# A change to a kernel

A Trainium2 kernel in raw Bass. Each change is traced through the code before it is run; then its result is given, and at the end why.

## The inputs

From the reference program:

~~~python
kernel_name = 'mk_decoder_postln_d1_seqx_r4_22a567'
~~~

The reference program's inputs, by name, type and shape:

~~~text
x: float32 [4, 512, 512]
itok_BxS_13_99985: int32 [4, 512]
ctx_2048: float32 [4, 512, 512]
L0_attn_w_attn: float32 [512, 1536]
L0_attn_b_attn: float32 [1536]
L0_attn_w_proj: float32 [512, 512]
L0_attn_b_proj: float32 [512]
L0_ffn_Wr: float32 [512, 8]
L0_ffn_Wg: float32 [8, 512, 352]
L0_ffn_Wu: float32 [8, 512, 352]
L0_ffn_Wd: float32 [8, 352, 512]
L0_ffn_Sg: float32 [512, 1408]
L0_ffn_Su: float32 [512, 1408]
L0_ffn_Sd: float32 [1408, 512]
L0_ffn_Wsg: float32 [512, 1]
~~~

## The kernel

This version passes the check below. Parts that the changes do not touch are left out, as marked.

~~~python
from contextlib import ExitStack
import numpy as np
import concourse.bass as bass
from concourse import mybir
F32 = mybir.dt.float32
F32R = mybir.dt.float32r
F16 = mybir.dt.float16
BF16 = mybir.dt.bfloat16
I32 = mybir.dt.int32
U32 = mybir.dt.uint32
ALU = mybir.AluOpType
ACT = mybir.ActivationFunctionType
AX = mybir.AxisListType.X
P = 128
# ... lines 15 to 20 stand in the diff
    def spread(slots, extra):
        out, taken = [], 0
        for n, s in enumerate(slots):
            out += s
            upto = len(extra) * (n + 1) // len(slots)
            out += extra[taken:upto]
            taken = upto
        return out
    steps = []
    for i in range(QT):
        steps += [("XT", 0, i)]
    steps += product("Q", 0) + product("K", 0) + [("RT1",)]
    steps += product("V", 0, 0) + [("CNT",), ("RT2", 0)] + product("V", 0, 1) + product("V", 0, 2)
    steps += spread([[("P1", 0, u)] for u in range(10)], product("Q", 1) + product("K", 1) + product("V", 0, 3))
    order = (0, 1, 3, 2)
    left = []
    for s in range(NG):
        b, at = s // 4, s % 4
        fill, early, soon = [], [], []
        if at == 0 and b:
            for i in range(QT):
                fill += product("V", b, i)
        if at == 1:
            turn = [("XT", b + 1, i) for i in range(QT)] if b + 1 < B else []
            out = [product("PR", b - 1, i) for i in range(QT)] if b else [[]] * QT
            fill += (out[0] + out[1] + out[2] + turn[2:] + out[3]) if b else []
            early = turn[:2]
            soon = [] if b else turn[2:]
            if b:
                fill += [("LN1", b - 1, i) for i in range(QT)]
        if s == NG - 2:
            fill += [("CW", n) for n in range(5)]
        if s == NG - 1:
            fill += [("CW", n) for n in range(5, 9)]
        head = product("Q", s + 2) + product("K", s + 2) if s + 2 < NG else []
# ... lines 56 to 71 stand in the diff
                    for i in (2 * n, 2 * n + 1):
                        steps += [("LN2", b - 1, i), ("ST", b - 1, i)]
                if s == NG - 1:
                    steps += [("ZB", b, n)]
                if n == 1 and at == 3 and b and b < B - 1:
                    steps += [("LZ", b)]
            p1, p2 = p1[4:], p2[4:]
        p2 = [x for pair in zip(p1, p2) for x in pair] + p2[len(p1):]
        keep = 0 if len(fill) > 4 or s == NG - 1 else 3
        left = p2[len(p2) - keep:]
        p2 = p2[:len(p2) - keep]
        slots = []
        for m, one in enumerate(p2):
            one = [one] + norm[m:m + 1] + soon[m:m + 1]
            if m in (6, 9) and s == 0:
                one += [("RT2", 1 + m // 9)]
            slots += [one]
        slots[-1] += norm[len(p2):]
        steps += spread(slots, fill)
        if s:
            steps += [("YH", s - 1)]
        if s == NG - 2:
            steps += [("LZ", B - 1)]
        elif at == 2 and b:
            for i in range(QT):
                steps += [("LN2", b - 1, i), ("ST", b - 1, i)]
        if at == 3 and b < B - 1:
            steps += [("ZB", b, i) for i in range(QT)]
    b = B - 1
    steps += [("DR",)] + [("PV", NG - 1, j) for j in order] + [("NH", 0), ("CW", 9), ("NH", 1)]
# ... lines 102 to 108 left out
def attention_phase(nc, sems, acc, store, ident, powm, xs_in, pos, table, x, w_attn, b_attn, w_proj, b_proj, tokens, ctx_w, sorted_x1, sorted_x2):
    B, T, C = x.shape
    H, D = 16, 32
    KC = C // P
    QT = T // P
    G = H // 4
    NG = B * G
    SCALE = float(D) ** -0.5
    AUX = 3 * D
    UNITS = 10
    STACK = 16 * 24
    E = ctx_w.shape[0]
    NT = B * QT
    NS = table.shape[2]
    steps = attention_steps(B, QT, NG)
    SHARED = ("XT", "Q", "K", "V", "PR", "M", "CW", "CNT")
    PARTS = ("Q", "K", "V", "PR")
    bank_of, use_of, uses = {}, {}, [0, 0]
    for s in steps:
        if s[0] in SHARED and (s[0] not in PARTS or s[-1] == 0):
            key = s[:-1] if s[0] in PARTS else s
            n = sum(uses) % 2
            bank_of[key], use_of[key] = n, uses[n]
            uses[n] += 1
    hi_order = {}
# ... lines 134 to 139 stand in the diff
        return s[0] not in PARTS or s[-1] == 2
    def key_of(s):
        return s[:-1] if s[0] in PARTS else s
    def s_segments(u):
        if u < 4:
            return [(3, u, 0)]
        if u < 8:
            return [(2, u - 4, 0), (0, u - 4, 3 * P)]
        return [(1, 2 * (u - 8), 0), (1, 2 * (u - 8) + 1, 2 * P)]
    def e_segments(u):
        if u < 4:
            return [(0, u, 0)]
        if u < 8:
            return [(1, u - 4, 0), (3, u - 4, 3 * P)]
        return [(2, 2 * (u - 8), 0), (2, 2 * (u - 8) + 1, 2 * P)]
    E_AT = {}
    for u in range(UNITS):
        for j, i, c0 in e_segments(u):
            E_AT[j, i] = (u, c0)
    with ExitStack() as ctx:
        def sb(name, shape, dt):
            return ctx.enter_context(nc.sbuf_tensor(f"attn_{name}", shape, dt))
        def sem(name):
            return sems.enter_context(nc.semaphore(f"attn_{name}"))
        WN, XN = KC * 3 * C, KC * T
# ... lines 165 to 172 left out
        ch_hi = sb("ch_hi", [P, 2, T], F32R)
        ch_lo = sb("ch_lo", [P, 2, T], F32R)
        qS = [sb(f"qS{s}", [P, 4, T], F32R) for s in range(3)]
        kS = [sb(f"kS{s}", [P, 4, T], F32R) for s in range(3)]
        p_f, v_f, y_f, flip = acc[:, 0:UNITS, :], acc[:, UNITS:UNITS + QT, :], acc[:, 14, :], acc[:, 15, :]
        yT_hi = sb("yT_hi", [P, G, T], F32R)
        yT_lo = sb("yT_lo", [P, G, T], F32R)
# ... lines 180 to 183 left out
        ones = sb("ones", [P, D], F32)
        onehot = sb("onehot", [P, 4], F32)
        mask = sb("mask", [P, T], F32)
        zero = sb("zero", [P, C], F32)
        rowmax = sb("rowmax", [P, 2, QT, 4], F32)
        rsum = sb("rsum", [P, T // D], F32)
# ... lines 190 to 209 left out
        psS = ctx.enter_context(nc.psum_tensor("psS", [P, 2, 512], F32))
        psE = ctx.enter_context(nc.psum_tensor("psE", [P, 2, 512], F32))
        psO = ctx.enter_context(nc.psum_tensor("psO", [P, 512], F32))
        psN = ctx.enter_context(nc.psum_tensor("psN", [P, 512], F32))
        psT = ctx.enter_context(nc.psum_tensor("psT", [P, 2, 512], F32))
        raw = [p_f[:, 0:4, :], p_f[:, 4:8, :], v_f]
# ... lines 216 to 221 left out
        tid_in = sem("tid_in")
        route = sem("route")
        sel_done = sem("sel_done")
        pos_done = sem("pos_done")
        w_in = [sem(f"w_in{n}") for n in range(4)]
        wp_in = sem("wp_in")
        z_rest_in = sem("z_rest_in")
        w_hi_done = sem("w_hi_done")
        w_lo_done = sem("w_lo_done")
        bqk_in = sem("bqk_in")
        bias_in = sem("bias_in")
        cw_in = [sem("cw_in2"), sem("cw_in3")]
        x_ready = [sem("x_ready0"), sem("x_ready1")]
        z_in = sem("z_in")
        x0_in = [sem("x0_in0"), sem("x0_in1"), z_rest_in, z_rest_in]
        zb_done = sem("zb_done")
        sh_full = [sem("sh_full0"), sem("sh_full1")]
        sh_free = [sem("sh_free0"), sem("sh_free1")]
        hi_done = sem("hi_done")
        stack_in = sem("stack_in")
        s_full = sem("s_full")
        max_done = sem("max_done")
        e_full = sem("e_full")
# ... lines 245 to 250 stand in the diff
        yl_done = sem("yl_done")
        zsum_done = sem("zsum_done")
        stats_done = sem("stats_done")
        mv_done = sem("mv_done")
        veps_done = sem("veps_done")
        rstd_done = sem("rstd_done")
        x1_done = sem("x1_done")
        x1_out = sem("x1_out")
        cw_rows = [x_in[:, 0, :], x_in[:, 1, :], zero[:], bv[:]]
        def cw_landed(n):
            return (x_ready[n % 4], 16 * (2 * (B - 1) + 1 + n // 4)) if n % 4 < 2 else (cw_in[n % 4 - 2], 16 * (n // 4 + 1))
        block = ctx.enter_context(nc.Block())
        @block.sync
        def _(sp):
            def load_x(b, i):
                if b > 1:
                    was = ("XT", b - 1, i + 2)
                    sp.wait_ge(sh_full[bank_of[was]], use_of[was] + 1)
                sp.dma_start(x_in[:, i % 2, :], x[b, i * P:(i + 1) * P, :]).then_inc(x_ready[i % 2], 16)
            for n in range(2):
                sp.dma_start(raw[0][:, 2 * n:2 * n + 2, :], w_attn[2 * n * P:(2 * n + 2) * P, 0:C].rearrange("(k p) n -> p k n", p=P)).then_inc(w_in[n], 16)
            for i in range(2):
                sp.dma_start(z[:, i, :], x[0, i * P:(i + 1) * P, :]).then_inc(x0_in[i], 16)
# ... lines 274 to 281 left out
            sp.dma_start(p_f[:, 0:4, :], w_proj.rearrange("(k p) n -> p k n", p=P)).then_inc(wp_in, 16)
            pieces = [(rows, done, n, min(n + 3, rows.shape[0] // P))
                      for rows, done in ((sorted_x1, clear1_done), (sorted_x2, clear2_done))
                      for n in range(0, rows.shape[0] // P, 3)]
            n_clear1, n_clear2 = (sum(piece[1] is done for piece in pieces) for done in (clear1_done, clear2_done))
            def clear():
                rows, done, lo, hi = pieces.pop(0)
                sp.dma_start(rows[lo * P:hi * P, :].rearrange("(n p) c -> p n c", p=P),
                             zero[:].unsqueeze(1).broadcast_to([P, hi - lo, C])).then_inc(done, 16)
            def load_cw(n):
# ... lines 292 to 294 left out
                elif n == 3:
                    was = ("V", B - 1, QT - 1)
                    sp.wait_ge(sh_free[bank_of[was]], use_of[was] + 1)
                else:
                    was = ("XT", B - 1, n + 2) if n < 2 else ("CW", n - 4)
# ... lines 300 to 302 left out
            for s in steps:
                if s[0] in ("Q", "K") and s[-1] == 2:
                    qk, g = "QK".index(s[0]), s[1]
                    sp.wait_ge(sh_free[bank_of[s[:2]]], use_of[s[:2]] + 1)
                    if g >= 3 and qk == 0:
                        sp.wait_ge(e_full, UNITS * (g - 2))
# ... lines 309 to 312 left out
                    for r, part in enumerate(parts):
                        for i in range(4):
                            if (qk, g, r) == (1, 2, 1):
                                continue
                            sp.dma_start(dst[r * D:(r + 1) * D, i, :].bitcast(F32),
                                         part[i * D:(i + 1) * D, qk, :].bitcast(F32)).then_inc(stack_in, 16)
                    if qk == 1 and g % 4 == 2 and 1 < g // 4 + 1 < B:
                        load_x(g // 4 + 1, 0)
                        load_x(g // 4 + 1, 1)
                    if (qk, g) == (1, NG - 1):
                        for n in range(4):
                            load_cw(n)
                    if g >= 3 and qk == 1:
                        for _ in range(min(4, len(pieces))):
# ... lines 327 to 329 left out
            sp.wait_ge(x1_out, 16 * QT * B)
# ... lines 331 to 333 left out
        def _(pool):
# ... lines 335 to 341 left out
            pool.memset(ones[:], 1.0).then_inc(consts_ready, 1)
            pool.memset(powm[:], -0.5).then_inc(consts_ready, 1)
            pool.wait_ge(zero_ready, 3)
            pool.affine_select(out=mask[:, 3 * P:T], in_=mask[:, 3 * P:T], compare_op=ALU.is_ge, fill=BELOW_ALL, base=0,
# ... lines 346 to 349 left out
            pool.memset(all_ones[:], 1.0).then_inc(consts_ready, 1)
            pool.iota(iota128, pattern=[[P, NT]], base=0, channel_multiplier=0,
                      allow_small_or_imprecise_dtypes=True).then_inc(consts_ready, 1)
            pool.iota(iota_s, pattern=[[1, NS]], base=0, channel_multiplier=0,
                      allow_small_or_imprecise_dtypes=True).then_inc(consts_ready, 1)
            pool.wait_ge(zero_ready, 5)
            pool.affine_select(out=below[:], in_=below[:], compare_op=ALU.is_gt, fill=0.0, base=0,
                               pattern=[[1, P]], channel_multiplier=-1).then_inc(consts_ready, 1)
            drop = pool.to_reg(0.0)
            pool.wait_ge(consts_ready, 8)
            for n, part in enumerate(kS):
                if n:
                    pool.wait_ge(onehot_done, n)
                pool.tensor_copy(part[AUX:AUX + 4, :, :],
                                 onehot[AUX:AUX + 4, :].unsqueeze(2).broadcast_to([4, 4, T])).then_inc(onehot_done, 1)
            pool.wait_ge(onehot_done, 3)
            for s in steps:
                kind = s[0]
                if kind == "P2":
                    G_, u = s[1:]
                    n = G_ * UNITS + u
                    pool.wait_ge(exp_done, n + 1)
                    blocks = p_f[:, u, :].rearrange("p (a n) -> p a n", n=P)
# ... lines 373 to 378 stand in the diff
                    pool.tensor_tensor(yT_lo[:, g % 4, :], y_f, yT_hi[:, g % 4, :].bitcast(F32), ALU.subtract).then_inc(yl_done, 1)
                elif kind == "ZB":
                    b, i = s[1:]
                    if b == 0:
                        pool.wait_ge(bias_in, 32)
                        pool.wait_ge(x0_in[i], 16)
                        pool.wait_ge(sh_full[bank_of["XT", 0, i]], use_of["XT", 0, i] + 1)
                    else:
                        pool.wait_ge(z_in, 16 * b)
                    pool.tensor_tensor(z[:, i, :], z[:, i, :], bp[:], ALU.add).then_inc(zb_done, 1)
                elif kind == "LN1":
                    b, i = s[1:]
                    if b == 0 and i == 0:
                        pool.wait_ge(consts_ready, 4)
                    pool.wait_ge(veps_done, b * QT + i + 1)
                    pool.tensor_tensor(rstd[:, i:i + 1], veps[:, i:i + 1], powm[:, i:i + 1], ALU.pow).then_inc(rstd_done, 1)
                elif kind == "ST":
                    b, i = s[1:]
                    if b == 0 and i == 0:
                        pool.wait_ge(pos_done, 1)
                        pool.wait_ge(clear1_done, 16 * -(-sorted_x1.shape[0] // (3 * P)))
                    pool.wait_ge(x1_done, b * QT + i + 1)
                    t = b * QT + i
# ... lines 402 to 405 left out
                elif kind == "LZ":
# ... lines 407 to 410 left out
        def _(pe):
            pe.wait_ge(ident_done, 1)
            for _ in range(24):
                pe.transpose(psO[:, 0:P], ident[:], ident[:])
# ... lines 415 to 423 left out
            def product(s, lhs, rhs):
                out = take(s)
                a, c = ((0, 0), (1, 0), (0, 1))[s[-1]]
                for k in range(KC):
                    last = pe.matmul(out, lhs[a](k), rhs[c](k), start=(s[-1] == 0 and k == 0), stop=(s[-1] == 2 and k == KC - 1))
                give(s, last)
            for s in steps:
                kind = s[0]
                if kind == "XT":
# ... lines 433 to 439 left out
                    for k in range(KC):
                        last = pe.transpose(out[:, k * P:(k + 1) * P], rows[:, k * P:(k + 1) * P], ident[:])
                    give(s, last)
                elif kind == "CW":
# ... lines 444 to 446 left out
                    for c in range(KC):
                        last = pe.transpose(out[:, c * P:(c + 1) * P], cw_rows[n % 4][:, c * P:(c + 1) * P], ident[:])
                    give(s, last)
# ... lines 450 to 472 left out
                elif kind == "PR":
                    b, i = s[1:3]
                    t0 = i * P
                    if (b, i, s[-1]) == (B - 1, QT // 2, 0):
                        pe.wait_ge(yl_done, 4 * B + 1)
# ... lines 478 to 483 left out
                elif kind == "P1":
                    g, u = s[1:]
                    n = g * UNITS + u
# ... lines 487 to 491 left out
                    for t, i, c0 in s_segments(u):
                        last = pe.matmul(psS[:, n % 2, c0:c0 + (t + 1) * P], q[0:AUX, i, t * P:(t + 1) * P],
                                         k[0:AUX, i, 0:(t + 1) * P], start=True, stop=True)
                    last.then_inc(s_full, 1)
                elif kind == "M":
                    g = s[1]
                    out = take(s)
                    pe.wait_ge(max_done, UNITS * (g + 1))
                    for t in range(QT):
                        last = pe.transpose(out[0:4, t * P:(t + 1) * P], rowmax[:, g % 2, t, :], ident[:])
                    give(s, last)
                elif kind == "P2":
                    g, u = s[1:]
                    n = g * UNITS + u
                    if u == 0:
                        pe.wait_ge(sh_free[bank_of["M", g]], use_of["M", g] + 1)
                        if g < 3:
                            pe.wait_ge(onehot_done, g + 1)
                    if n >= 2:
                        pe.wait_ge(exp_done, n - 1)
                    q, k = qS[g % 3], kS[g % 3]
                    for j, i, c0 in e_segments(u):
                        last = pe.matmul(psE[:, n % 2, c0:c0 + (QT - j) * P], k[0:AUX + 4, i, j * P:(j + 1) * P],
                                         q[0:AUX + 4, i, j * P:T], start=True, stop=True)
                    last.then_inc(e_full, 1)
                elif kind == "PV":
                    g, j = s[1:]
                    if j != 3:
                        pe.wait_ge(mask_done, UNITS * g + (4, 8, 10)[j])
                    if j == 0:
                        if g == 0:
                            pe.wait_ge(consts_ready, 4)
                        if g:
                            pe.wait_ge(norm_done, g)
# ... lines 526 to 536 stand in the diff
            act.dma_start(bqk[:], b_attn[0:2 * C].rearrange("(c p) -> p c", p=P),
                          allow_slow_non_contiguous=True).then_inc(bqk_in, 16)
            act.dma_start(tid[:], tokens.rearrange("(t p) -> p t", p=P), allow_slow_non_contiguous=True).then_inc(tid_in, 16)
            for s in steps:
                kind = s[0]
                if s == ("XT", 0, 0):
                    for n in range(2):
                        act.wait_ge(w_in[n], 16)
                        act.copy(w_hi[:, 2 * n:2 * n + 2, 0:C], raw[0][:, 2 * n:2 * n + 2, :]).then_inc(w_hi_done, 1)
                if s == ("Q", 0, 0):
                    for n in (1, 2):
                        act.wait_ge(w_in[n + 1], 16)
                        act.copy(w_hi[:, :, n * C:(n + 1) * C], raw[n]).then_inc(w_hi_done, 1)
                    act.wait_ge(bqk_in, 16)
                if kind == "XT":
                    i = s[2]
                    act.wait_ge(sh_full[bank_of[s]], use_of[s] + 1)
                    act.copy(xT_hi[:, :, i * P:(i + 1) * P], psT[:, bank_of[s], :].rearrange("p (k t) -> p k t", k=KC)).then_inc(hi_done, 1)
                    if s[1] and i < 2:
                        act.dma_start(x_in[:, i, :], x[s[1], (i + 2) * P:(i + 3) * P, :]).then_inc(x_ready[i], 16)
                elif kind == "CW":
                    e, k = s[1] // KC, s[1] % KC
                    act.wait_ge(sh_full[bank_of[s]], use_of[s] + 1)
                    act.copy(cw_hi[:, e, :, k * P:(k + 1) * P],
                             psT[:, bank_of[s], :].rearrange("p (c n) -> p c n", c=KC)).then_inc(hi_done, 1)
                elif kind in ("Q", "K") and s[-1] == 2:
# ... lines 563 to 567 left out
                    act.activation(ch_hi[:, qk, :], psT[:, bank_of[s[:2]], :], ACT.Identity,
                                   bias=bqk[:, qk * G + g % 4:qk * G + g % 4 + 1]).then_inc(hi_done, 1)
                    if qk == 1 and g < 3:
                        if g < 2:
                            act.wait_ge(hi_done, hi_order[s[:2]] + 1)
                        for r in (0, 2) if g < 2 else ():
                            for i in range(4):
                                act.dma_start(kS[g % 3][r * D:(r + 1) * D, i, :].bitcast(F32),
                                              ch_hi[i * D:(i + 1) * D, 1, :].bitcast(F32)).then_inc(stack_in, 16)
                        act.wait_ge(sh_free[bank_of[s[:2]]], use_of[s[:2]] + 1)
                        for i in range(4):
                            act.dma_start(kS[g % 3][D:2 * D, i, :].bitcast(F32),
                                          ch_lo[i * D:(i + 1) * D, 1, :].bitcast(F32)).then_inc(stack_in, 16)
                    if s == ("K", 0, 2):
                        act.wait_ge(wp_in, 16)
                        act.copy(wp_hi[:], p_f[:, 0:4, :]).then_inc(w_hi_done, 1)
                elif kind == "M":
                    act.wait_ge(sh_full[bank_of[s]], use_of[s] + 1)
                    act.mul(qS[s[1] % 3][AUX:AUX + 4, :, :], psT[0:4, bank_of[s], :].unsqueeze(1).broadcast_to([4, 4, T]),
                            -1.0).then_inc(sh_free[bank_of[s]], 1)
                elif kind == "P2":
                    g, u = s[1:]
                    n = g * UNITS + u
# ... lines 591 to 598 stand in the diff
                    act.wait_ge(norm_done, g + 1)
                    if g % 4 == 0 and g:
                        was = ("PR", g // 4 - 1, QT - 1)
                        act.wait_ge(sh_full[bank_of[was]], use_of[was] + 1)
                    act.copy(yT_hi[:, g % 4, :], y_f).then_inc(yh_done, 1)
                elif kind == "NH":
                    g, at = NG - 1, slice(s[1] * T // 2, (s[1] + 1) * T // 2)
                    act.wait_ge(norm_done, g + s[1] + 1)
                    act.copy(yT_hi[:, g % 4, at], y_f[:, at]).then_inc(yh_done, 1)
        @block.vector
        def _(dve):
            stage = [0]
            def then(ins):
                stage[0] += 1
                ins.then_inc(route, 1)
                dve.wait_ge(route, stage[0])
            def full(ap, shape, at):
                return ap.unsqueeze(at).broadcast_to(shape)
            for s in steps:
                kind = s[0]
                if s == ("XT", 0, 0):
                    for n in range(2):
                        part = (slice(None), slice(2 * n, 2 * n + 2), slice(0, C))
                        dve.wait_ge(w_hi_done, n + 1)
                        dve.tensor_tensor(w_lo[part], raw[0][:, 2 * n:2 * n + 2, :], w_hi[part].bitcast(F32), ALU.subtract).then_inc(w_lo_done, 1)
                if s in (("Q", 0, 0), ("K", 0, 0)):
                    n = 1 + "QK".index(s[0])
                    part = (slice(None), slice(None), slice(n * C, (n + 1) * C))
                    dve.wait_ge(w_hi_done, n + 2)
                    dve.tensor_tensor(w_lo[part], raw[n], w_hi[part].bitcast(F32), ALU.subtract).then_inc(w_lo_done, 1)
                if s == ("Q", 0, 0):
                    dve.wait_ge(consts_ready, 4)
                if kind == "XT":
                    i = s[2]
                    dst = (slice(None), slice(None), slice(i * P, (i + 1) * P))
# ... lines 634 to 636 left out
                elif kind == "CW":
                    e, k = s[1] // KC, s[1] % KC
                    dst = (slice(None), e, slice(None), slice(k * P, (k + 1) * P))
# ... lines 640 to 642 left out
                elif kind == "RT1":
# ... lines 644 to 646 left out
                    for e in range(1, E):
                        last = dve.tensor_scalar(above[:, e, :], tid[:], float(25000 // E * e), None, ALU.is_ge)
                    then(last)
# ... lines 650 to 654 left out
                elif s == ("RT2", 0):
# ... lines 656 to 659 left out
                    for t in range(NT):
                        then(dve.tensor_tensor(pre[:, t + 1, :], total[:, t, :], pre[:, t, :], ALU.add))
                elif s == ("RT2", 1):
                    shape = [P, E, NT]
                    then(dve.tensor_tensor(more, full(pre[:, NT, :], shape, 2), full(iota128, shape, 1), ALU.is_gt))
                    then(dve.tensor_reduce(ntile, more, AX, ALU.add))
                    then(dve.memset(ends[:, 0:1], 0.0))
                    for e in range(E):
                        then(dve.tensor_tensor(ends[:, e + 1:e + 2], ends[:, e:e + 1], ntile[:, e:e + 1], ALU.add))
                    then(dve.tensor_scalar(base, ends[:, 0:E], float(P), None, ALU.mult))
                elif s == ("RT2", 2):
                    within = counted[:, 0:NT * E].rearrange("p (t e) -> p t e", t=NT)
                    shape = [P, NT, E]
                    then(dve.tensor_tensor(posf, within, pre[:, 0:NT, :], ALU.add))
                    then(dve.tensor_tensor(posf, posf, full(base, shape, 1), ALU.add))
                    then(dve.tensor_tensor(picked, posf, sel, ALU.mult))
                    then(dve.tensor_reduce(picked1, picked, AX, ALU.add))
# ... lines 677 to 679 left out
                    then(dve.tensor_reduce(tabf, past, AX, ALU.add))
                    then(dve.tensor_copy(table[:, 0, :], tabf))
                elif kind in ("Q", "K") and s[-1] == 2:
                    g = s[1]
                    qk = "QK".index(kind)
                    if s == ("Q", 0, 2):
                        dve.wait_ge(bqk_in, 16)
                    dve.wait_ge(hi_done, hi_order[s[:2]] + 1)
                    dve.scalar_tensor_tensor(ch_lo[:, qk, :], psT[:, bank_of[s[:2]], :], bqk[:, qk * G + g % 4:qk * G + g % 4 + 1],
                                             ch_hi[:, qk, :].bitcast(F32), ALU.add, ALU.subtract).then_inc(sh_free[bank_of[s[:2]]], 1)
                elif kind == "V" and s[-1] == 2:
                    dve.wait_ge(sh_full[bank_of[s[:3]]], use_of[s[:3]] + 1)
                    if s[1:3] == (0, 0):
                        dve.wait_ge(bias_in, 32)
                    dve.tensor_tensor(v_f[:, s[2], :], psT[:, bank_of[s[:3]], :], bv[:], ALU.add).then_inc(sh_free[bank_of[s[:3]]], 1)
                    if s == ("V", 0, 2, 2):
                        dve.wait_ge(w_hi_done, 5)
                        dve.tensor_tensor(wp_lo[:], p_f[:, 0:4, :], wp_hi[:].bitcast(F32), ALU.subtract).then_inc(w_lo_done, 1)
                elif kind == "P1":
                    g, u = s[1:]
                    n = g * UNITS + u
                    dve.wait_ge(s_full, n + 1)
                    for t, i, c0 in s_segments(u):
                        scores = psS[:, n % 2, c0:c0 + (t + 1) * P]
                        last = dve.tensor_tensor_reduce(scores, scores, mask[:, (3 - t) * P:T], 1.0, BELOW_ALL, ALU.add, ALU.max,
                                                        rowmax[:, g % 2, t, i:i + 1])
                    last.then_inc(max_done, 1)
# ... lines 707 to 713 stand in the diff
                        dve.reciprocal(rsum[:], flip.rearrange("p (a d) -> p a d", d=D)[:, :, 0]).then_inc(flip_done, 1)
                        dve.wait_ge(flip_done, 3 * g + 2)
                        dve.transpose(flip.rearrange("p (a d) -> p a d", d=D), rsum[:].unsqueeze(2).broadcast_to([P, T // D, D])).then_inc(flip_done, 1)
                    else:
                        dve.wait_ge(flip_done, 3 * g + 3)
                        if g:
                            dve.wait_ge(yl_done, g)
                        dve.tensor_tensor(y_f, psO[:], flip, ALU.mult).then_inc(norm_done, 1)
                elif kind == "NH":
                    g, half = NG - 1, s[1]
                    at, n = slice(half * T // 2, (half + 1) * T // 2), T // D // 2
# ... lines 725 to 731 stand in the diff
                    dve.reciprocal(rsum[:, half * n:(half + 1) * n], blocks[:, :, 0]).then_inc(flip_done, 1)
                    dve.wait_ge(flip_done, done + 2)
                    dve.transpose(blocks, rsum[:, half * n:(half + 1) * n].unsqueeze(2).broadcast_to([P, n, D])).then_inc(flip_done, 1)
                    dve.wait_ge(flip_done, done + 3)
                    dve.tensor_tensor(y_f[:, at], psO[:, at], flip[:, at], ALU.mult).then_inc(norm_done, 1)
                    dve.wait_ge(yh_done, g + half + 1)
                    dve.tensor_tensor(yT_lo[:, g % 4, at], y_f[:, at], yT_hi[:, g % 4, at].bitcast(F32), ALU.subtract).then_inc(yl_done, 1)
                elif kind == "PR" and s[-1] == 2:
                    b, i = s[1:3]
                    dve.wait_ge(sh_full[bank_of[s[:3]]], use_of[s[:3]] + 1)
                    dve.wait_ge(zb_done, b * QT + i + 1)
                    dve.tensor_tensor(z[:, i, :], psT[:, bank_of[s[:3]], :], z[:, i, :], ALU.add).then_inc(sh_free[bank_of[s[:3]]], 1)
                    dve.wait_ge(sh_free[bank_of[s[:3]]], use_of[s[:3]] + 1)
                    dve.bn_stats(stats[:, i, :], z[:, i, :]).then_inc(stats_done, 1)
                elif kind == "LN1":
                    b, i = s[1:]
                    dve.wait_ge(stats_done, b * QT + i + 1)
                    dve.bn_aggr(mv[:, i, :], stats[:, i, :]).then_inc(mv_done, 1)
                    dve.wait_ge(mv_done, b * QT + i + 1)
                    dve.tensor_scalar(veps[:, i:i + 1], mv[:, i, 1:2], EPS, None, ALU.add).then_inc(veps_done, 1)
                elif kind == "LN2":
                    b, i = s[1:]
                    dve.wait_ge(rstd_done, b * QT + i + 1)
# ... lines 755 to 760 left out
def products(pe, out, lhs, rhs, chunks):
    n = 0
    for a, c in ((0, 0), (0, 1), (1, 0)):
        for k in range(chunks):
            last = pe.matmul(out, lhs[a](k), rhs[c](k), start=(n == 0), stop=(n == 3 * chunks - 1))
            n += 1
    return last
def chosen_phase(nc, sems, store, ident, powm, xs_in, table, C, sorted_x, sorted_y, E, acc):
    KC = C // P
    NS = table.shape[2]
    with ExitStack() as ctx:
        def sb(name, shape, dt):
            return ctx.enter_context(nc.sbuf_tensor(f"chosen_{name}", shape, dt))
        def sem(name):
            return sems.enter_context(nc.semaphore(f"chosen_{name}"))
# ... lines 776 to 788 left out
        psX = ctx.enter_context(nc.psum_tensor("chosen_psX", [P, 2, 512], F32))
        psG = ctx.enter_context(nc.psum_tensor("chosen_psG", [P, 2, 512], F32))
        psH = ctx.enter_context(nc.psum_tensor("chosen_psH", [P, 2, 512], F32))
# ... lines 792 to 826 left out
        def _(pe):
            def turn_x(s):
# ... lines 829 to 831 left out
                for k in range(KC):
                    last = pe.transpose(psX[:, s % 2, k * P:(k + 1) * P], xs[:, s % 4, k * P:(k + 1) * P], ident[:])
                last.then_inc(x_turned, 1)
# ... lines 835 to 843 left out
            def turn_h(s):
# ... lines 845 to 847 left out
                for k in range(KC):
                    last = pe.transpose(psH[:, s % 2, k * P:(k + 1) * P], h_f[:, s % 2, k * P:(k + 1) * P], ident[:])
                last.then_inc(h_turned, 1)
# ... lines 851 to 890 left out
        def _(dve):
# ... lines 892 to 895 left out
            def residual(s):
# ... lines 897 to 900 left out
                dve.tensor_tensor(rows, psY[:, s % 2, :], xs[:, s % 4, :], ALU.add).then_inc(z_done, 1)
# ... lines 902 to 908 left out
                dve.tensor_scalar(veps[:, s % 2:s % 2 + 1], mv[:, s % 2, 1:2], EPS, None, ALU.add).then_inc(veps_done, 1)
# ... lines 910 to 931 left out
def routed_phase(nc, sems, ident, powm, acc, x2_in, chosen_pos, chosen_y, chosen_stored, out_dram, sorted_x, sorted_y, router, experts, shared):
    NT, C = acc.shape[1:]
# ... lines 934 to 939 left out
    CH = shared[0].shape[1] // P
    RW = E + 1
    QN = 512
    NQ = NT * P // QN
    QT = QN // P
    HALF = NQ // 2
    steps = [(q, c) for q in range(NQ) for c in range(CH)]
    PART = HALF * CH
    WG, WD = KC * F, FC * C
    WU = 2 * KC * P
    with ExitStack() as ctx:
        def sb(name, shape, dt):
            return ctx.enter_context(nc.sbuf_tensor(f"routed_{name}", shape, dt))
        def sem(name):
            return sems.enter_context(nc.semaphore(f"routed_{name}"))
# ... lines 955 to 968 left out
        x_hi, x_lo = (part[:].rearrange("p b (k n) -> p b k n", k=KC) for part in (h_hi, h_lo))
# ... lines 970 to 982 left out
        ones = sb("ones", [P, P], BF16)
# ... lines 984 to 1001 left out
        before = gu_raw[:, 1536:1536 + E * E].rearrange("p (e f) -> p e f", e=E)
# ... lines 1003 to 1167 left out
        def _(pool):
# ... lines 1169 to 1177 left out
            pool.memset(ones[:], 1.0).then_inc(consts, 1)
# ... lines 1179 to 1223 left out
        def _(pe):
            def turn(t):
# ... lines 1226 to 1231 left out
                for k in range(KC):
                    last = pe.transpose(turned[t % 2][:, k * P:(k + 1) * P], acc[:, t, k * P:(k + 1) * P], ident[:])
                last.then_inc(turn_full, 1)
            def moving(q):
                at = (q % HALF) * QN
                return [lambda k, x=x: x[q // HALF][:, k, at:at + QN] for x in (xT_hi, xT_lo)]
# ... lines 1238 to 1244 left out
            def logits_turn(q):
# ... lines 1246 to 1248 left out
                for i in range(QT):
                    last = pe.transpose(ps_turn[:, i * RW:(i + 1) * RW], lgT[:, i * P:(i + 1) * P], ident[0:RW, 0:RW])
                last.then_inc(lg_full, 1)
            def shared_up(n, between=None):
# ... lines 1253 to 1257 left out
                for m, out in ((0, s_gate[slot]), (1, s_up[slot])):
                    if n == COUNT_AT and m == 1:
                        pe.wait_ge(count_read, 1)
                    at = m * KC * P
                    for g, (w, x_part) in enumerate(((s_hi, x[0]), (s_hi, x[1]), (s_lo, x[0]))):
                        for k in range(KC):
                            last = pe.matmul(out, w[:, slot, at + k * P:at + (k + 1) * P], x_part(k),
# ... lines 1265 to 1267 left out
                last.then_inc(s_up_full, 1)
            def shared_down(n, tiles=range(QT)):
# ... lines 1270 to 1273 left out
                for i in tiles:
# ... lines 1275 to 1283 left out
                    last = pe.matmul(s_y[i], h[1], w[0], start=False, stop=(c == CH - 1))
                    if n == len(steps) - 1:
                        last.then_inc(s_last, 1)
                if QT - 1 in tiles and n < len(steps) - 1:
                    last.then_inc(s_down, 1)
            def counts():
# ... lines 1290 to 1295 left out
                pe.matmul(out[:, NT * E:2 * NT * E], ones[:], s, start=True, stop=True).then_inc(count_full, 1)
            def turn_x(s):
# ... lines 1298 to 1300 left out
                for k in range(KC):
                    last = pe.transpose(t_x[s % 2][:, k * P:(k + 1) * P], xs[:, s % 3, k * P:(k + 1) * P], ident[:])
                last.then_inc(x_turned, 1)
            def up(s, b):
# ... lines 1305 to 1307 left out
                x = [lambda k, part=part: part[:, s % 2, k, :] for part in (x_hi, x_lo)]
                for m, out in ((0, t_gate[s % 2]), (1, t_up[s % 2])):
                    if s < 2 and m == 1:
                        pe.wait_ge(s_read, (HALF - 1) * QT + s + 1)
                    w = [lambda k, part=part: part[:, bass.ds(b, 1), m * WG + k * F:m * WG + (k + 1) * F].rearrange("p a n -> p (a n)")
                         for part in (gu_hi, gu_lo)]
                    last = products(pe, out, x, w, KC)
                last.then_inc(up_full, 1)
            def turn_h(s):
# ... lines 1317 to 1321 left out
                for k in range(FC):
                    last = pe.transpose(t_hT[0:rows[k], k * P:(k + 1) * P], t_h[:, s % 2, k * P:k * P + rows[k]], ident[:])
                last.then_inc(h_turned, 1)
# ... lines 1325 to 1375 left out
        def _(act):
# ... lines 1377 to 1411 left out
            def split_gu(m, changed, version, b):
                with act.If(changed > 0):
                    part = slice(m * WG, (m + 1) * WG)
                    act.wait_ge(gu_in[m], ONE + version * 16 + 16)
                    act.copy(gu_hi[:, bass.ds(b, 1), part].rearrange("p a n -> p (a n)"), gu_raw[:, part]).then_inc(gu_high, 1)
# ... lines 1417 to 1420 left out
            def split_first(part):
                if part < 2:
                    cols = slice(part * WG, (part + 1) * WG)
                    act.wait_ge(gu_in[part], ONE + 16)
# ... lines 1425 to 1433 left out
            def turn_hi(t):
                act.wait_ge(turn_full, t + 1)
                at = (t % (HALF * QT)) * P
                act.copy(xT_hi[t // (HALF * QT)][:, :, at:at + P], turned[t % 2].rearrange("p (k n) -> p k n", k=KC)).then_inc(turn_high, 1)
# ... lines 1438 to 1497 left out
        def _(dve):
# ... lines 1499 to 1503 left out
            def bcast(ap, shape, at):
                return ap.unsqueeze(at).broadcast_to(shape)
# ... lines 1506 to 1509 left out
            def route_gates():
                whole = [P, NT, E]
                dve.wait_ge(exp_done, 2)
                then(dve.tensor_reduce(row, ex, AX, ALU.add))
                then(dve.reciprocal(row, row))
                then(dve.tensor_tensor(pr, ex, bcast(row, whole, 2), ALU.mult))
                then(dve.tensor_scalar(gate[:], gate[:], 1.0, None, ALU.add))
                then(dve.reciprocal(gate[:], gate[:]))
            def route_rank(hf):
# ... lines 1519 to 1525 left out
                then(dve.tensor_tensor(larger, larger, same, ALU.add))
                then(dve.tensor_reduce(rank[:, hf * HT:(hf + 1) * HT, :], larger, AX, ALU.add))
            def route_select():
                dve.tensor_scalar(sel_b[:], rank, float(TOP), None, ALU.is_lt).then_inc(sel_done, 1)
                for k in range(TOP):
                    then(dve.tensor_scalar(sel[k][:], rank, float(k), None, ALU.is_equal))
                    then(dve.tensor_tensor(picked, sel[k][:], pr, ALU.mult))
                    then(dve.tensor_reduce(coef[k][:], picked, AX, ALU.add))
            def route_count():
# ... lines 1535 to 1538 left out
                for t in range(NT):
                    then(dve.tensor_tensor(pre[:, t + 1, :], total[:, t, :], pre[:, t, :], ALU.add))
            def route_places():
                shape = [P, E, NT]
                then(dve.tensor_tensor(more, bcast(pre[:, NT, :], shape, 2), bcast(iota128[:], shape, 1), ALU.is_gt))
                then(dve.tensor_reduce(ntile, more, AX, ALU.add))
                then(dve.memset(ends[:, 0:1], 0.0))
                for e in range(E):
                    then(dve.tensor_tensor(ends[:, e + 1:e + 2], ends[:, e:e + 1], ntile[:, e:e + 1], ALU.add))
                then(dve.tensor_scalar(base, ends[:, 0:E], float(P), None, ALU.mult))
                shape = [P, NT, E]
                then(dve.tensor_tensor(posf, within, pre[:, 0:NT, :], ALU.add))
                then(dve.tensor_tensor(posf, posf, bcast(base, shape, 1), ALU.add))
                for k in range(TOP):
                    then(dve.tensor_tensor(picked, posf, sel[k][:], ALU.mult))
                    then(dve.tensor_reduce(picked1, picked, AX, ALU.add))
                    dve.tensor_copy(pos[k][:], picked1).then_inc(pos_done, 1)
                    dve.wait_ge(pos_done, k + 1)
            def route_tables():
# ... lines 1558 to 1560 left out
                then(dve.tensor_reduce(tabf[:, 0, :], past, AX, ALU.add))
                then(dve.tensor_tensor(past, past, bcast(some[:, 0:E - 1], shape, 1), ALU.mult))
                then(dve.tensor_reduce(tabf[:, 1, :], past, AX, ALU.add))
# ... lines 1564 to 1567 left out
                then(dve.tensor_tensor(tabf[:, 0, :], tabf[:, 0, :], tabf[:, 1, :], ALU.add))
                then(dve.tensor_scalar(tabf[:, 2, :], tabf[:, 0, :], 2.0, -2.0, ALU.is_ge, ALU.mult))
                then(dve.tensor_tensor(tabf[:, 0, :], tabf[:, 0, :], tabf[:, 2, :], ALU.add))
                dve.tensor_scalar(t_slot, tabf[:, 0, :], -1.0, 1.0, ALU.mult, ALU.add).then_inc(table_done, 1)
# ... lines 1572 to 1595 left out
            def shared_out(q, tiles=range(QT)):
                if q < NQ - 1:
                    dve.wait_ge(s_down, (q + 1) * CH)
                for i in tiles:
# ... lines 1600 to 1606 left out
                    dve.scalar_tensor_tensor(acc[:, t, :], s_y[i], gate[:, t:t + 1], acc[:, t, :], ALU.mult, ALU.add).then_inc(s_read, 1)
# ... lines 1608 to 1613 left out
            def split_first(part):
                if part < 2:
                    cols = slice(part * WG, (part + 1) * WG)
                    dve.wait_ge(gu_high, part + 1)
# ... lines 1618 to 1621 left out
            def split_gu(m, changed, version, b):
                with dve.If(changed > 0):
                    part = slice(m * WG, (m + 1) * WG)
                    dve.wait_ge(gu_high, version * 2 + m + 1)
                    dve.tensor_tensor(gu_lo[:, bass.ds(b, 1), part].rearrange("p a n -> p (a n)"), gu_raw[:, part],
                                      gu_hi[:, bass.ds(b, 1), part].rearrange("p a n -> p (a n)").bitcast(F32), ALU.subtract).then_inc(gu_low, 1)
# ... lines 1628 to 1632 left out
            def routed_add(t):
                for k in range(TOP):
# ... lines 1635 to 1640 left out
                    dve.scalar_tensor_tensor(acc[:, t, :], got[:, n % 4, :], coef[k][:, t:t + 1], acc[:, t, :],
                                             ALU.mult, ALU.add).then_inc(added, 1)
            def moments(t):
# ... lines 1644 to 1647 left out
                dve.tensor_scalar(veps[:, t:t + 1], mv[:, t, 1:2], EPS, None, ALU.add).then_inc(veps_done, 1)
# ... lines 1649 to 1651 left out
            def turn_lo(t):
                dve.wait_ge(turn_high, t + 1)
                at = (t % (HALF * QT)) * P
                dst = (slice(None), slice(None), slice(at, at + P))
# ... lines 1656 to 1765 left out
def decoder_kernel(nc, x, itok, ctx_w, w_attn, b_attn, w_proj, b_proj, wr, wg, wu, wd, sg, su, sd, wsg, out):
    B, T, C = x.shape
    NT, E, KC = B * T // P, ctx_w.shape[0], C // P
# ... lines 1769 to 1773 left out
    with ExitStack() as keep, ExitStack() as sems:
        ident = keep.enter_context(nc.sbuf_tensor("ident", [P, P], F32))
        powm = keep.enter_context(nc.sbuf_tensor("powm", [P, T // P], F32))
        pos = keep.enter_context(nc.sbuf_tensor("chosen_pos", [P, NT], U32))
        table = keep.enter_context(nc.sbuf_tensor("chosen_table", [1, 1, tiles1], I32))
        x2_in = [sems.enter_context(nc.semaphore(f"x2_in{n}")) for n in range(T // P + B - 1)]
        xs_in = [sems.enter_context(nc.semaphore(f"xs_in{n}")) for n in range(4)]
        acc = keep.enter_context(nc.sbuf_tensor("acc", [P, NT, C], F32))
        with ExitStack() as weights:
            store = weights.enter_context(nc.sbuf_tensor("store", [P, 2 * E * KC * C], F32R))
# ... lines 1784 to 1807 left out
~~~

## The check

Each version is built for the chip and then run in the instruction-level simulator with its race detector on. The run must end, and the outputs must be finite and agree with the reference within bounds. A version can fail by a data race, a semaphore race, a deadlock, NaN or inf, wrong values, a read of memory that it has not written, or a refusal by the build. The simulator fills memory that was never written with NaN and refuses most reads of bytes that still belong to an earlier tile.

## Change 1, to the kernel above

~~~diff
--- before.py
+++ after.py
@@ -15,6 +15,8 @@
 EPS = 1e-5
 ONE = 1
 BELOW_ALL = -1e30
+def in_sums(g, NG):
+    return g < NG - 3
 def attention_steps(B, QT, NG):
     def product(kind, *at):
         return [(kind, *at, part) for part in range(3)]
@@ -56,16 +58,31 @@
         p1 = [("P1", s + 1, u) for u in range(10)] if s + 1 < NG else []
         p2 = [("P2", s, u) for u in range(10)]
         norm = [("NORM", s - 1, n) for n in range(3)] if s else []
+        summed = s and in_sums(s - 1, NG)
+        pieces = [("PV", s - 1, j) for j in order] if summed else []
+        if summed:
+            steps += pieces[:1]
         for n, one in enumerate(head):
             steps += [one] + left[n:n + 1] + (p1[n - 3:n - 2] if n >= 3 else [])
             if n == 3:
                 steps += [("M", s)]
+            if summed and n < 3:
+                steps += [("AD", s - 1, n)]
+            if summed and n >= 3:
+                steps += pieces[n - 2:n - 1]
+                if n == 3:
+                    steps += [("AD", s - 1, 3)]
+                    if at == 3 and b and b < B - 1:
+                        steps += [("LZ", b)]
         if not head:
             steps += p1[:2] + [("M", s)]
             p1 = p1[2:]
         else:
             p1 = p1[3:]
-        if s:
+        if summed:
+            steps += p1[:1] + early[:1] + [("RS", s - 1)] + early[1:]
+            p1 = p1[1:]
+        elif s:
             for n, j in enumerate(order):
                 steps += [("PV", s - 1, j)] + p1[n:n + 1] + p2[n:n + 1] + early[n:n + 1]
                 if s == NG - 2 and n < 2:
@@ -134,6 +151,10 @@
     for s in steps:
         if s[0] in ("XT", "CW") or (s[0] in ("Q", "K") and s[-1] == 2):
             hi_order[s[:-1] if s[0] in ("Q", "K") else s] = len(hi_order)
+    def pv_before(g):
+        return sum(QT + in_sums(n, NG) for n in range(g))
+    def pv_all(g):
+        return pv_before(g + 1)
     def first(s):
         return s[0] not in PARTS or s[-1] == 0
     def closing(s):
@@ -245,6 +266,7 @@
         exp_done = sem("exp_done")
         mask_done = sem("mask_done")
         pv_done = sem("pv_done")
+        sum_done = sem("sum_done")
         flip_done = sem("flip_done")
         norm_done = sem("norm_done")
         yh_done = sem("yh_done")
@@ -373,6 +395,21 @@
                     at = blocks[:, 0:1, :] if u < 4 else blocks[:, 0:4:3, :] if u < 8 else blocks[:, 0:4:2, :]
                     pool.affine_select(out=at, in_=at, compare_op=ALU.is_ge, fill=drop, base=0,
                                        pattern=[[0, at.shape[1]], [1, P]], channel_multiplier=-1).then_inc(mask_done, 1)
+                elif kind == "AD":
+                    g, part = s[1:]
+                    if part < 2:
+                        heads = slice(2 * part, 2 * part + 2)
+                        at, more_p = p_f[:, heads, P:T], p_f[:, 4 + 2 * part:6 + 2 * part, 0:3 * P]
+                        pool.wait_ge(pv_done, pv_before(g) + 1)
+                        pool.wait_ge(mask_done, UNITS * g + 6 + 2 * part)
+                    elif part == 2:
+                        at, more_p = p_f[:, 0:4, 3 * P:T], p_f[:, 4:8, 3 * P:T]
+                        pool.wait_ge(sum_done, 4 * g + 2)
+                    else:
+                        at, more_p = p_f[:, 0:4, 2 * P:T], p_f[:, 8:10, :].rearrange("p u (h n) -> p (u h) n", h=2)
+                        pool.wait_ge(mask_done, UNITS * (g + 1))
+                        pool.wait_ge(sum_done, 4 * g + 3)
+                    pool.tensor_tensor(at, at, more_p, ALU.add).then_inc(sum_done, 1)
                 elif kind == "YH":
                     g = s[1]
                     pool.wait_ge(yh_done, g + 1)
@@ -526,11 +563,18 @@
                         if g % 4 == 0:
                             for i in range(QT):
                                 pe.wait_ge(sh_free[bank_of["V", g // 4, i]], use_of["V", g // 4, i] + 1)
-                    for to, values in ((psO, lambda i: v_f[:, j, (g % 4) * P + i * D:(g % 4) * P + (i + 1) * D]), (psN, lambda i: ones[:])):
+                    kinds = [(psO, lambda i: v_f[:, j, (g % 4) * P + i * D:(g % 4) * P + (i + 1) * D]), (psN, lambda i: ones[:])]
+                    for to, values in kinds[:1] if in_sums(g, NG) else kinds:
                         for i in range(4):
                             u, c0 = E_AT[j, i]
                             last = pe.matmul(to[i * D:(i + 1) * D, j * P:T], values(i), p_f[:, u, c0:c0 + (QT - j) * P],
                                              start=(j == 0), stop=(j == 2), tile_position=(0, i * D))
+                    last.then_inc(pv_done, 1)
+                elif kind == "RS":
+                    g = s[1]
+                    pe.wait_ge(sum_done, 4 * (g + 1))
+                    for i in range(4):
+                        last = pe.matmul(psN[i * D:(i + 1) * D, :], ones[:], p_f[:, i, :], start=True, stop=True, tile_position=(0, i * D))
                     last.then_inc(pv_done, 1)
         @block.scalar
         def _(act):
@@ -591,8 +635,11 @@
                     act.wait_ge(e_full, n + 1)
                     if u == 0 and g == 0:
                         act.wait_ge(w_lo_done, 5)
-                    if u in (0, 4, 8) and g:
-                        act.wait_ge(pv_done, QT * (g - 1) + {0: 1, 4: 3, 8: 4}[u])
+                    if g and in_sums(g - 1, NG):
+                        if u == 0:
+                            act.wait_ge(pv_done, pv_all(g - 1))
+                    elif u in (0, 4, 8) and g:
+                        act.wait_ge(pv_done, pv_before(g - 1) + {0: 1, 4: 3, 8: 4}[u])
                     act.activation(p_f[:, u, :], psE[:, n % 2, :], ACT.Exp, scale=SCALE).then_inc(exp_done, 1)
                 elif kind == "YH":
                     g = s[1]
@@ -707,7 +754,7 @@
                 elif kind == "NORM":
                     g, part = s[1:]
                     if part == 0:
-                        dve.wait_ge(pv_done, QT * (g + 1))
+                        dve.wait_ge(pv_done, pv_all(g))
                         dve.transpose(flip, psN[:]).then_inc(flip_done, 1)
                     elif part == 1:
                         dve.wait_ge(flip_done, 3 * g + 1)
@@ -725,7 +772,7 @@
                     blocks = flip[:, at].rearrange("p (a d) -> p a d", d=D)
                     done = 3 * (NG - 1) + 3 * half
                     if half == 0:
-                        dve.wait_ge(pv_done, QT * (g + 1))
+                        dve.wait_ge(pv_done, pv_all(g))
                         dve.wait_ge(yl_done, g)
                     dve.transpose(flip[:, at], psN[:, at]).then_inc(flip_done, 1)
                     dve.wait_ge(flip_done, done + 1)
~~~

### Trace

1. Hunks in order.
 - `in_sums(g, NG)` is true for g < NG-3.
 - The step list gains PV pieces in the head, `AD`, `RS` and a moved `LZ`.
 - `pv_before` and `pv_all` count `pv_done`.
 - Semaphore `sum_done` is added.
 - Pool gains `AD`, which adds p_f rows in place (SBUF).
 - PE's PV drops the psN half for summed groups, and `RS` writes psN.
 - ACT's P2 waits change.
 - DVE's NORM and NH take new `pv_done` targets.

2. Constants. `w_attn` slices and the 512-wide banks give T = C = 512, QT = 4, UNITS = 10, G = 4. `v_f` = acc rows 10:14 and `flip` = row 15 fit NT = 16, so B = 4 and NG = 16. Summed groups are g = 0..12, so summed steps are s = 1..13. `head` is non-empty for s+2 < 16, which is s ≤ 13, so every summed s has six head entries and all four pieces are emitted: PV j=0 before the head, then `pieces[1]` at n=3, `[2]` at n=4 and `[3]` at n=5. The order is 0,1,3,2.

3. Is the sum arithmetically the old psN? Head i had j=0 from p_f[i, 0:512]; j=1 at output 128:512 from p_f[4+i, 0:384]; j=3 at 384:512 from p_f[4+i, 384:512]; j=2 at 256:512 from p_f[8+i//2, (i%2)*256..].
 - AD 0 adds rows 4:6, 0:384 to rows 0:2, 128:512.
 - AD 1 does the same with rows 6:8 and 2:4.
 - AD 2 adds rows 4:8, 384:512 to rows 0:4, 384:512.
 - AD 3 adds rows 8:10 viewed as four runs of 256 to rows 0:4, 256:512. Row stride 512 is twice 256, so `(u h)` has the single step 256, and index 2u+h is the head number.

 The shapes [128,2,384], [128,4,128] and [128,4,256] match on both sides. The same terms are summed, in fp32.

4. Does AD destroy data PV still needs? Only rows 0:4 are written, and PV j=0 alone reads them. AD 0 and AD 1 wait `pv_done >= pv_before(g)+1`. For g=0 that is 1, for g=6 it is 31, for g=12 it is 61: exactly the first PV of that group. PV j=1,3,2 and AD both only read rows 4:10.

5. Do Pool's own earlier writes reach AD? Pool P2 increments `mask_done` once per unit. AD 0 reads rows 4,5 and waits 10g+6; AD 1 reads rows 6,7 and waits 10g+8; AD 2 waits `sum_done` 4g+2, which follows both; AD 3 waits 10(g+1) and 4g+3. The Trainium skill's GPSIMD page says consecutive Pool instructions are no barrier between cores. Each dependence here has a semaphore wait, and each core keeps its own partitions in any case.

6. Could Pool wait on a mask it issues later? `left` holds three P2 entries when `fill` has at most four. With summed s, p1 goes from 10 to 7 to 6, the zip gives 12 entries plus u=6..9, and the last three are u = 7, 8, 9. In the next head they sit at n = 0, 1, 2, each ahead of the AD of the same n. AD 1 needs u=7 (n=0) and AD 3 at n=3 needs u=9 (n=2). Where `fill` is long, `keep` is 0, `left` is empty and all ten came earlier. No self-wait arises.

7. PE order for s = 5: PV(4,0), Q part 0, P2(4,7) if left, the other head parts, P1(6,0), M(5), PV(4,1), ..., PV(4,2), P1, XT, RS(4). For g=4, `left` is empty, since s=4 has twelve V fills. PV(4,0) waits `mask_done` 44 and `norm_done` 4; NORM(3) stands in the slots of s=4. The V frees for batch 1 come from the fill of s=4, also earlier. PV j=3 has no mask wait, but PV j=1 waited for 10g+8 before it. RS waits `sum_done` 20, whose ADs need only PV(4,0) and masks. No cycle appears.

8. First trip s=1: PV(0,0) waits for V(0,0..3), all in the prologue, and `consts_ready` 4. P2(0,7..9) are in `left`. PV(0,0) needs only masks 0..3, issued in s=0. AD 0 then waits `pv_done` 1, and RS(0) waits `sum_done` 4.

9. Is psN safe under RS? Its last reader is NORM(g-1) part 0. The `norm_done` g wait at PV(g,0) is earlier on PE, and `norm_done` follows the flip chain of `flip_done` waits. Four matmuls with `start=True` write quadrants 0..3 of the bank; the Trainium skill's PSUM page makes the cleared zone bank by quadrant, so they do not clear each other. Each writes 512 fp32 columns, one bank. `ones` is [128,32], K=128.

10. Does NORM read complete data? `pv_all(0)` = 5, `pv_all(6)` = 35, `pv_all(12)` = 65, each the RS increment. The TensorE page gives matmuls completing in program order, so psO is finished too. For NG-3 = 13, `pv_all` = 69; for 14, 73; for 15, 77. RS always precedes NORM in `steps`, because NORM enters the slots.

11. ACT overwrites p_f in P2(g). With g-1 summed, u=0 waits `pv_all(g-1)`; this covers all PVs and RS, and RS had waited for all four ADs, hence their reads and writes. Later units follow on ACT's queue. P2(14) has g-1 = 13, unsummed: thresholds 65+1, 65+3 and 65+4, matching order 0,1,3,2. For g=0 both branches are skipped. RS(s-1) precedes P2(s,0), so no wait points forward.

12. XT early entries and the psT banks. AD and RS are outside `SHARED`, so bank numbering follows the new list consistently. XT(b+1) still follows the head, and the next batch's Q starts at `at == 2`. V overwrites v_f after `sh_full` from a PE product behind every PV of the old batch.

13. `LZ`: the old line's cases are s = 7 and 11, both summed, now at n=3, emitted once each. LN2 and ST of b-1 are at the end of the preceding s; ZB is at the end of this one. LZ's own lines are left out; its place relative to those is unchanged.

14. Legality: GpSimd operands are all fp32 SBUF, and no PSUM is touched. One semaphore is added; the total cannot be formed from the printed lines. `pieces` in `attention_steps` is local and does not meet the sync block's list.

15. Weighing. The riskiest new access is the in-place AD on rows 0:4 between PV j=0 and the next exp. It is closed by `pool.wait_ge(pv_done, pv_before(g) + 1)` on one side, and by `pe.wait_ge(sum_done, 4 * (g + 1))` with `act.wait_ge(pv_done, pv_all(g - 1))` on the other. No fault was found, and a pass is expected. The residue is the unseen LZ lines and the semaphore total.

Verdict before the run: it passes the check (chance of passing: 88 in 100).

### Result

The version passed the check. It also gave the right result on a Trainium2 chip.

## Why change 1 passed

A near version failed with a data race:

~~~text
RaceCondition: Single-core race (core 0)
WRITE(store) without proper synchronization with prior op READ(store) which is PE instruction #223, but this WRITE is only synchronized with PE instructions through #216.
Prior Instruction I-1494 :  PE Matmult out=[dt.float32@psT_set+512:[[1024, 128], [1, 512]]] in=[dt.float32r@store_set+12288:[[16384, 128], [1, 512]], dt.float32r@store_set+6528:[[16384, 128], [1, 128]]] start_tensor_calc=False stop_tensor_calc=False tile_size=(128, 128) tile_position=(0, 0) 
[cut]
~~~

From that version to this one:

~~~diff
--- before.py
+++ after.py
@@ -62,5 +62,5 @@
         pieces = [("PV", s - 1, j) for j in order] if summed else []
         if summed:
-            steps += pieces[:1] + early[:1]
+            steps += pieces[:1]
         for n, one in enumerate(head):
             steps += [one] + left[n:n + 1] + (p1[n - 3:n - 2] if n >= 3 else [])
@@ -70,5 +70,5 @@
                 steps += [("AD", s - 1, n)]
             if summed and n >= 3:
-                steps += pieces[n - 2:n - 1] + (early[1:2] if n == 3 else [])
+                steps += pieces[n - 2:n - 1]
                 if n == 3:
                     steps += [("AD", s - 1, 3)]
@@ -81,5 +81,5 @@
             p1 = p1[3:]
         if summed:
-            steps += p1[:1] + [("RS", s - 1)]
+            steps += p1[:1] + early[:1] + [("RS", s - 1)] + early[1:]
             p1 = p1[1:]
         elif s:
~~~

The easiest place to break is `early`. In the step with `at == 1`, the head still holds the Q and K products of group s + 2, the last group of the current batch. They read that batch's turned x, while `("XT", b + 1, i)` makes ACT overwrite columns of `xT_hi` after only `act.wait_ge(sh_full[bank_of[s]], use_of[s] + 1)`. That semaphore covers PE work up to the XT transposes. The line that keeps it right is `steps += p1[:1] + early[:1] + [("RS", s - 1)] + early[1:]`: both XTs follow all six head parts. The TensorE page gives matmuls completing in program order, so `sh_full` then covers those reads.

The near version put `early[:1]` in front of the head and `early[1:2]` at n == 3, with K parts 1 and 2 still to come. Its message shows a WRITE of `store` synchronized with PE only through #216, against a READ by PE instruction #223, a Matmult into psT with start and stop False. The writer's line is cut; likely it is a split of the early XT into `xT_hi` or its low part. The deciding rule comes from code and message: the wait must cover the last reader. The in-place `AD` is closed separately by `pv_before(g) + 1`, `sum_done` and `pv_all(g - 1)`.

The trace in hindsight. The forecast was right. Step 7 has one slip in its list for s = 5: it puts all the other head parts before P1(6,0), M(5) and PV(4,1), but K parts 1 and 2 come after them, at n = 4 and n = 5; its conclusion stands. Steps 4, 5, 9, 10 and 11 hold: the thresholds recount as 1, 31 and 61 for AD, 5, 35 and 65 for NORM, and 65+1, 65+3 and 65+4 for P2(14). Step 12 records "XT(b+1) still follows the head", the placement the near version lacked, but never ties it to the head products' reads of `xT_hi`, and step 15 ranks AD as riskiest instead. B = 4 in step 2 was inferred from `acc` row 15. Steps 13 and 14 left open the LZ lines and the semaphore total; the pass settles both for this build, and the chip run gave the right result.

To carry over. When a reordered step list moves the step that refills a buffer, list the products still to be issued that read the old contents, and check that the semaphore the writer waits on is raised after the last of them in PE order.
